# A change to a kernel

A Trainium2 kernel in raw Bass. Each change is traced through the code before it is run; then its result is given, and at the end why.

## The inputs

From the reference program:

~~~python
kernel_name = 'mk_hybrid_d1_jaxref_r4_ea9ce1'
~~~

The reference program's inputs, by name, type and shape:

~~~text
L0_attn_a_x: float32 [4, 1024, 512]
L0_attn_a_in_proj_w: float32 [2192, 512]
L0_attn_a_conv_w: float32 [1152, 4]
L0_attn_a_conv_b: float32 [1152]
L0_attn_a_dt_bias: float32 [16]
L0_attn_a_A_log: float32 [16]
L0_attn_a_D: float32 [16]
L0_attn_a_norm_w: float32 [1024]
L0_attn_a_out_proj_w: float32 [512, 1024]
L0_attn_b_in_proj_w: float32 [512, 2368]
L0_attn_b_conv_w: float32 [1280, 4]
L0_attn_b_conv_b: float32 [1280]
L0_attn_b_A_log: float32 [64]
L0_attn_b_D: float32 [64]
L0_attn_b_dt_bias: float32 [64]
L0_attn_b_norm_w: float32 [1024]
L0_attn_b_out_proj_w: float32 [1024, 512]
L0_ffn_in_gamma: float32 [512]
L0_ffn_in_beta: float32 [512]
L0_ffn_agg_w: float32 [512, 512]
L0_ffn_agg_b: float32 [512]
L0_ffn_pn_gamma: float32 [512]
L0_ffn_pn_beta: float32 [512]
L0_ffn_d1_w: float32 [512, 2048]
L0_ffn_d1_b: float32 [2048]
L0_ffn_d2_w: float32 [2048, 512]
L0_ffn_d2_b: float32 [512]
L0_ffn_bc_w: float32 [512, 512]
L0_ffn_bc_b: float32 [512]
L0_ffn_gate_w: float32 [512, 512]
L0_ffn_gate_b: float32 [512]
L0_ffn_out_gamma: float32 [512]
L0_ffn_out_beta: float32 [512]
~~~

## The kernel

This version passes the check below. Parts that the changes do not touch are left out, as marked.

~~~python
from contextlib import ExitStack
import concourse.bass as bass
from concourse import mybir
F32 = mybir.dt.float32
F32R = mybir.dt.float32r
BF16 = mybir.dt.bfloat16
ALU = mybir.AluOpType
ACT = mybir.ActivationFunctionType
P = 128
DM = 512
KD = DM // P
E = 1024
# ... lines 13 to 15 left out
SUP = 256
NSUP = TOK // SUP
SUP_PER_BATCH = SEQ // SUP
TAPS = 4
HALO = TAPS - 1
LN_EPS = 1e-5
FLOOR = -104.0
FREE = 2
# ... lines 24 to 36 left out
    for _ in range(count):
# ... lines 38 to 50 left out
        self.tag, self.H, self.HP, self.N = tag, heads, head_dim, state
# ... lines 52 to 56 left out
        self.rows = P
# ... lines 58 to 69 left out
def arenas(nc, ctx):
    words = {"w": KD * (2 * E + 2 * P + 64), "cv": 10 * SUP, "pre": 10 * (HALO + SUP), "z": KE * SUP, "x": 4 * DM}
    return {k: ctx.enter_context(nc.sbuf_tensor(f"shared_{k}", [P, n], F32)) for k, n in words.items()}
# ... lines 73 to 107 left out
class FirstNorm:
# ... lines 109 to 113 left out
    def on_vector(self, dve, link):
# ... lines 115 to 120 left out
        self.nc.vector.tensor_scalar(ln_v[:], mv[:, :, 1], LN_EPS, None, ALU.add).then_inc(self.var_ready, 1)
# ... lines 122 to 129 left out
class FirstGroup:
# ... lines 131 to 135 left out
    def on_vector(self, dve, link):
        stats, mv = self.norm["stats"], self.norm["mv"]
        dve.wait_ge(self.x_loaded, 16)
        for t in range(4):
            ins = self.nc.vector.bn_stats(stats[:, t, :], self.x_in[:, t, :])
        link(ins)
        for t in range(4):
            ins = self.nc.vector.bn_aggr(mv[:, t, :], stats[:, t, :])
        ins.then_inc(self.stats_ready, 1)
    def on_gpsimd(self, pool):
# ... lines 146 to 148 left out
        self.nc.gpsimd.tensor_scalar(v_in[:], mv[:, :, 1], LN_EPS, None, ALU.add).then_inc(self.scale_chain, 1)
# ... lines 150 to 153 left out
    def on_scalar(self, act):
        shift, r_in = self.norm["shift"], self.norm["r_in"]
        act.wait_ge(self.shift_ready, 1)
        for t in range(4):
            self.nc.scalar.activation(self.x_in[:, t, :], self.x_in[:, t, :], ACT.Identity, bias=shift[:, t:t + 1],
                                      scale=r_in[:, t:t + 1]).then_inc(self.x1_ready, 1)
def build_constants(nc, ctx, ffn_w, mixers, weights, arena, mixer_signals, x_src, warm_bank):
    def sb(name, shape, dt=F32):
        return ctx.enter_context(nc.sbuf_tensor(name, shape, dt))
    c = {}
    c["ident"] = sb("ident", [P, P])
    c["tri_le"] = sb("tri_le", [P, P])
    c["tri_gt"] = sb("tri_gt", [P, P])
    c["ones"] = sb("ones", [P, P])
# ... lines 168 to 174 left out
    c["of_head"] = sb("of_head", [P, 8])
    c["low_row"], c["sign_row"] = sb("low_row", [P, 1]), sb("sign_row", [P, 1])
    c["l_row"], c["s_row"] = sb("l_row", [P, 1]), sb("s_row", [P, 1])
# ... lines 178 to 190 left out
    made, built = (ctx.enter_context(nc.semaphore(n)) for n in ("const_made", "const_built"))
    first_norm = FirstNorm(nc, c, arena, mixers[0], mixer_signals)
    with nc.Block() as block:
        @block.sync
        def _(sp):
# ... lines 196 to 199 left out
        def _(act):
# ... lines 201 to 205 left out
        def _(pool):
            k = [0]
            def step(ins):
                ins.then_inc(made, 1)
                k[0] += 1
                pool.wait_ge(made, k[0])
# ... lines 212 to 236 left out
        def _(pe):
            pe.wait_ge(made, c["ident_steps"])
            keep_running(nc, warm_bank, c["ident"], 14)
        @block.vector
        def _(dve):
            dve.wait_ge(made, c["steps"])
            nc.vector.tensor_reduce(c["of_head"][:], hd[:].rearrange("p o e c -> p (o e) c"), mybir.AxisListType.X, ALU.add).then_inc(built, 1)
            nc.vector.tensor_reduce(c["low_row"][:], low[:].rearrange("p a b -> p (a b)"), mybir.AxisListType.X, ALU.add
                                    ).then_inc(built, 1)
            nc.vector.tensor_reduce(c["l_row"][:], lrow[:].rearrange("p a b -> p (a b)"), mybir.AxisListType.X, ALU.add
                                    ).then_inc(built, 1)
            nc.vector.tensor_reduce(c["quad_row"][:], c["ident"][:].rearrange("p (q e) -> p e q", e=32)[:, 0:1, :],
                                    mybir.AxisListType.X, ALU.add).then_inc(built, 1)
            dve.wait_ge(built, 4)
            nc.vector.tensor_scalar(c["sign_row"][:], c["low_row"][:], -2.0, 1.0, ALU.mult, ALU.add).then_inc(built, 1)
            nc.vector.tensor_scalar(c["s_row"][:], c["l_row"][:], -1.0, 1.0, ALU.mult, ALU.add).then_inc(built, 1)
            dve.wait_ge(built, 6)
            count = [6]
            def link(ins):
                count[0] += 1
                ins.then_inc(built, 1)
                dve.wait_ge(built, count[0])
            first_norm.on_vector(dve, link)
    return c
def mixer_phase(nc, sig, before, cfg, c, arena, later, psum, x_src, x_dst, w):
    H, HP, N, NS = cfg.H, cfg.HP, cfg.N, cfg.slots
# ... lines 263 to 271 stand in the diff
    ctx = ExitStack()
    with ctx:
        def sb(name, shape, dt=F32):
            return ctx.enter_context(nc.sbuf_tensor(f"{cfg.tag}_{name}", shape, dt))
        x_in, w_in = mixer_inputs(arena, cfg)
        w_out = sb("w_out", [P, KE, DM])
        conv_w, conv_b, norm_w, dt_bias, a_log, d_skip = (c["vectors"][cfg.tag][k] for k in (
# ... lines 279 to 285 stand in the diff
        xnT = sb("xnT", [P, KD, SUP])
        pre = cut(arena["pre"], 0, NB, HALO + SUP)
        cv = cut(arena["cv"], 0, NB, SUP)
        xs = sb("xs", [P, KE, SUP])
        bcs = sb("bcs", [P, 2, SUP])
        z_raw = cut(arena["z"], 0, KE, SUP)
        zs = sb("zs", [P, KE, SUP])
        raw, sp_e = sb("raw", [P, 2, H]), sb("sp_e", [P, 2, H])
        dt = sb("dt", [P, 2, H])
        a_step = sb("a_step", [P, 2, H])
# ... lines 296 to 308 stand in the diff
        state = sb("state", [P, E // 2]) if FOLD else sb("state", [P, E])
        e_fold = sb("e_fold", [P, 2, H // 2]) if FOLD else None
# ... lines 311 to 316 left out
        work, seg, ybank = psum["work"], psum["seg"], psum["y"]
# ... lines 318 to 341 left out
        xt_full = sig("xt_full")
        xt_ready = sig("xt_ready")
        bt_ready = sig("bt_ready")
        aa_ready = sig("aa_ready")
        xdt_done = sig("xdt_done")
        cs3_ready = sig("cs3_ready")
        hilo_ready = sig("hilo_ready")
# ... lines 349 to 354 stand in the diff
        kept = sig("kept")
        folded = sig("folded")
        y1_ready = sig("y1_ready")
        skip_done = sig("skip_done")
        y1x_ready = sig("y1x_ready")
        xw_ready = sig("xw_ready")
        dec_done = sig("dec_done")
        state_ready = sig("state_ready")
        seg_full = sig("seg_full")
        seg_taken = sig("seg_taken")
# ... lines 365 to 378 left out
        b_and_g = ["BG"] if FOLD else ["BT", "GT"]
        def state_steps(j):
            return [f"state{j}"] if FOLD else [f"state{j}a", f"state{j}b"]
        def head(prev, nxt):
# ... lines 383 to 420 left out
            return steps
        def unit_bank(p, k):
# ... lines 423 to 430 stand in the diff
            return (j * NS + s) % DECAYS
        def is_use(step):
            return not step.startswith(("seg", "ydiag", "ident", "xT"))
# ... lines 434 to 439 left out
        class Section:
# ... lines 441 to 445 left out
            def bank(self, name):
                return work[(self.parity + self.uses.index(name)) % 2]
        FIRST = len(pro_steps)
# ... lines 449 to 452 left out
        def first():
# ... lines 454 to 502 left out
        with nc.Block() as block:
            @block.sync
            def _(sp):
# ... lines 506 to 568 left out
            def _(pe):
                def project(dst, col, m):
                    for k in range(KD):
                        mm = nc.tensor.matmul(dst, w_in[:, k, col:col + m], xnT[:, k, :],
# ... lines 573 to 578 stand in the diff
                    return mm
                def use(name, sec):
# ... lines 581 to 587 left out
                    bank = sec.bank(name)
# ... lines 589 to 639 left out
                    elif name[:5] == "state":
                        j = int(name[5])
                        pe.wait_ge(xw_ready, FREE + 2 * i + j + 1)
# ... lines 643 to 667 left out
                def state_part(j, sec):
# ... lines 669 to 671 left out
                    for part in range(2):
                        cols = slice(part * 256, part * 256 + 256)
                        first = nc.tensor.matmul(sec.bank(f"yoff{j}a")[:, cols], bcs[0:N, 1, j * P:(j + 1) * P],
# ... lines 675 to 677 left out
                        second = nc.tensor.matmul(sec.bank(f"yoff{j}b")[:, cols], bcs[N:P, 0, j * P:(j + 1) * P],
                                                  state[N:P, cols], start=True, stop=True)
                    first.then_inc(work_full, 1)
                    second.then_inc(work_full, 1)
                def x_turn(i, k):
# ... lines 683 to 685 left out
                    if k == 0:
                        pe.wait_ge(seg_taken, FREE + 2 * i * NS)
                    for q in range(4):
                        mm = nc.tensor.transpose(x_bank(k)[:, q * P:(q + 1) * P],
                                                 xs[:, half * 4 + q, j * P:(j + 1) * P], ident[:])
                    mm.then_inc(xt_full, 1)
                def seg_unit(tile, p, xt_last=None):
                    pe.wait_ge(lhs_ready, tile + 1)
                    pe.wait_ge(rhs_ready[p // 2], tile + 1)
# ... lines 695 to 700 stand in the diff
                                              rhs[p // 2][r:r + 32, 4 * half:4 * half + 4, :].rearrange("p h l -> p (h l)"),
                                              start=True, stop=True)
                        if k % 2 == 1:
# ... lines 704 to 723 stand in the diff
                    pe.wait_ge(y1x_ready, FREE + tile + 1)
                    pe.wait_ge(yz_done, FREE + 2 * tile)
                    if not cfg.gate_first:
                        pe.wait_ge(sq_done, FREE + 2 * tile)
                    for b in range(KE):
                        mm = nc.tensor.matmul(ybank[:, b * P:(b + 1) * P], y1[:, b * P:(b + 1) * P], ident[:],
                                              start=(b % 4 == 0), stop=False, is_transpose=True,
                                              skip_group_check=True)
                    mm.then_inc(y1_added, 1)
                def run(sec, steps):
                    for name in steps:
# ... lines 735 to 743 left out
                        else:
# ... lines 745 to 748 left out
                            else:
                                if s == "0":
                                    pe.wait_ge(xdt_done, FREE + 2 * sec.i + j + 1)
# ... lines 752 to 767 left out
            def _(act):
                steps = Steps()
                def link(ins):
                    ins.then_inc(a_chain, 1)
# ... lines 772 to 781 left out
                def block_copy(sec, b):
# ... lines 783 to 786 left out
                    bank = sec.bank(f"blk{b}")
                    nc.scalar.copy(pre[0:m, b, HALO:], bank[0:m, 0:SUP])
                    nc.scalar.activation(cv[0:m, b, :], bank[0:m, 0:SUP], ACT.Identity, bias=conv_b[0:m, b:b + 1],
                                         scale=conv_w[0:m, b, TAPS - 1:TAPS]).then_inc(tap_ready, 1)
# ... lines 791 to 796 left out
                def silus(sec):
                    n = sec.n
                    act.wait_ge(conv_done, FREE + (n + 1) * NB)
                    act.wait_ge(xt_ready, FREE + 4 * n)
                    for j in range(2):
                        tokens = slice(j * P, (j + 1) * P)
                        nc.scalar.activation(xs[:, :, tokens], cv[:, 0:KE, tokens], ACT.Silu).then_inc(silu_done, 1)
                    act.wait_ge(y1_ready, FREE + 4 * n)
                    if FOLD:
                        nc.scalar.activation(bcs[:, 0, :], cv[:, KE, :], ACT.Silu)
                        nc.scalar.activation(bcs[0:N, 1, :], cv[N:P, KE, :], ACT.Silu).then_inc(silu_done, 1)
                    else:
                        nc.scalar.activation(bcs[:], cv[:, KE:NB, :], ACT.Silu).then_inc(silu_done, 1)
                def gate_silu(i):
                    act.wait_ge(yz_done, FREE + 4 * i)
                    act.wait_ge(z_ready, FREE + 6 * i + 6)
                    nc.scalar.activation(zs[:], z_raw[:], ACT.Silu, scale=cfg.gate_scale
                                         ).then_inc(zs_done, 1)
                    nc.scalar.preload_act_table_set(EXP_LN_TABLE)
                def xt_copy(sec, k):
                    j, half = divmod(k, 2)
# ... lines 818 to 824 stand in the diff
                    act.wait_ge(work_full, sec.full(b_and_g[0]))
                    act.wait_ge(state_ready, FREE + 4 * sec.i)
                    nc.scalar.copy(bt[:].rearrange("p j n -> p (j n)"), sec.bank(b_and_g[0])[:, 0:2 * N]
                                   ).then_inc(bt_ready, 1)
                def sums_exp(i):
                    act.wait_ge(cs3_ready, i + 1)
                    act.wait_ge(dec_done, FREE + 2 * i)
                    act.wait_ge(y1_ready, FREE + 4 * i)
                    nc.scalar.activation(e3[:], cs3[:], ACT.Exp).then_inc(e3_ready, 1)
                def slot_bound(sec, j, s):
# ... lines 835 to 846 stand in the diff
                        cols = slice(half * 4, half * 4 + 4)
                        act.wait_ge(yz_done, FREE + 2 * tile + half + 1)
                        if half == 0:
                            act.wait_ge(rs_ready, FREE + tile)
                        src = yz[:, cols, :] if cfg.gate_first else \
                            ybank[:, half * 512:(half + 1) * 512].rearrange("p (b t) -> p b t", b=4)
                        nc.scalar.activation(sq[:, cols, :], src, ACT.Square).then_inc(sq_done, 1)
                def out_rsqrt(tile):
# ... lines 855 to 857 left out
                    nc.scalar.activation(rr[:], rr[:], ACT.Exp, scale=-0.5).then_inc(r1_ready, 1)
# ... lines 859 to 1020 left out
            def _(dve):
                steps = Steps()
                def link(ins):
                    ins.then_inc(v_chain, 1)
                    dve.wait_ge(v_chain, steps.next())
                def norm_stats(n):
# ... lines 1027 to 1032 left out
                    nc.vector.tensor_scalar(ln_v[:], mv[:, :, 1], LN_EPS, None, ALU.add).then_inc(var_ready, 1)
# ... lines 1034 to 1039 left out
                def dt_raw(sec):
                    dve.wait_ge(work_full, sec.full("dt"))
                    nc.vector.tensor_tensor(raw[:], sec.bank("dt")[:, 0:2 * H].rearrange("p (j h) -> p j h", j=2),
                                            dt_bias[:].unsqueeze(1).to_broadcast([P, 2, H]), ALU.add
                                            ).then_inc(raw_ready, 1)
                    dve.wait_ge(raw_ready, FREE + sec.n + 1)
                    nc.vector.scalar_tensor_tensor(out=sp_e[:], in0=raw[:], scalar=-1.0, in1=raw[:],
# ... lines 1047 to 1052 stand in the diff
                                                 ALU.mult))
                    link(nc.vector.tensor_scalar(a_step[:], a_step[:], -1.0, FLOOR, ALU.mult, ALU.max))
                    link(nc.vector.tensor_tensor(a_step[:], a_step[:], a_high[:].unsqueeze(1).to_broadcast([P, 2, H]),
                                                 ALU.mult))
                def conv_blocks(sec, group):
                    dve.wait_ge(tap_ready, FREE + sec.n * NB + group[-1] + 1)
                    for t in range(HALO):
                        for b in group:
                            m = cfg.blocks[b][1]
                            ins = nc.vector.scalar_tensor_tensor(
                                out=cv[0:m, b, :], in0=pre[0:m, b, t:t + SUP], scalar=conv_w[0:m, b, t:t + 1],
                                in1=cv[0:m, b, :], op0=ALU.mult, op1=ALU.add)
                            if t == HALO - 1:
                                ins.then_inc(conv_done, 1)
                            else:
                                ins.then_inc(v_chain, 1)
# ... lines 1069 to 1077 left out
                def keep_column(sec):
                    n = sec.n
                    dve.wait_ge(kept, FREE + n)
                    k = c["keep"][:, n:n + 1] if isinstance(n, int) else c["keep"][:, bass.ds(n, 1)]
                    nc.vector.tensor_scalar(kcol[:], ones[:, 0:1], k, None, ALU.mult).then_inc(kcol_ready, 1)
                def next_decays(sec):
                    n = sec.n
                    dve.wait_ge(hilo_ready, FREE + 2 * n)
                    steps4 = a_step[:].rearrange("p j (g e) -> p (j g) e", e=8).unsqueeze(2).to_broadcast(
                        [P, 2 * NS, 2, 8])
                    for d in range(ND):
                        rows4 = aa[:, d].rearrange("p j g a e -> p (j g) a e")
                        nc.vector.tensor_scalar(rows4[:, :, 0:2, :], steps4, FLOOR, None, ALU.max)
                        ins = nc.vector.tensor_scalar(rows4[:, :, 2:4, :], steps4, FLOOR, -1.0, ALU.max, ALU.mult)
                    ins.then_inc(aa_ready, 1)
                def make_xdt(sec, j):
# ... lines 1094 to 1110 stand in the diff
                def sums(sec):
                    dve.wait_ge(work_full, sec.full("sums"))
                    dve.wait_ge(e3_ready, FREE + sec.n)
                    nc.vector.tensor_copy(cs3[:].rearrange("p a j h -> p (a j h)"), sec.bank("sums")[:, 0:6 * H]
                                          ).then_inc(cs3_ready, 1)
                def masked_gt(sec):
                    dve.wait_ge(work_full, sec.full(b_and_g[-1]))
# ... lines 1118 to 1125 stand in the diff
                    sums_of = sec.bank(f"small{j}")[0:R, 0:NSET * P]
                    flat = [t[0:R].rearrange("p k l -> p (k l)") for t in (hi, parts)]
                    link(nc.vector.tensor_scalar(flat[0], sums_of, c["sign_row"][0:R], None, ALU.mult))
                    nc.vector.scalar_tensor_tensor(out=flat[1], in0=sums_of, scalar=c["low_row"][0:R],
                                                   in1=flat[0].bitcast(F32), op0=ALU.mult, op1=ALU.add
                                                   ).then_inc(hilo_ready, 1)
                def exponent_sides(tile):
                    flat = [t[0:R].rearrange("p k l -> p (k l)") for t in (parts, l_side)]
                    dve.wait_ge(hilo_ready, FREE + tile + 1)
# ... lines 1135 to 1145 stand in the diff
                    for q in range(2):
                        name = f"yoff{j}" + "ab"[q]
                        dve.wait_ge(work_full, sec.full(name))
                        if q == 0:
                            if j == 0:
                                dve.wait_ge(kept, FREE + sec.i + 1)
                            dve.wait_ge(e3_ready, FREE + sec.i + 1)
                            dve.wait_ge(y1_added, FREE + tile)
                        hh = H // 2
                        nc.vector.tensor_tensor(y1[:, q * 512:(q + 1) * 512].rearrange("p (h q) -> p h q", h=hh),
                                                sec.bank(name)[:, :].rearrange("p (h q) -> p h q", h=hh),
                                                e3[:, 0, j, q * hh:(q + 1) * hh].unsqueeze(2).to_broadcast([P, hh, HP]),
                                                ALU.mult).then_inc(y1_ready, 1)
                def slot_mult(sec, j, s):
                    tile = 2 * sec.i + j
# ... lines 1161 to 1168 stand in the diff
                    dve.wait_ge(dec_done, FREE + tile + 1)
                    if FOLD:
                        dve.wait_ge(work_full, sec.full(f"state{j}"))
                        nc.vector.tensor_tensor(state[:], state[:], sec.bank(f"state{j}")[:, :], ALU.add
# ... lines 1173 to 1180 left out
                def gate(sec, j, halves=(0, 1)):
# ... lines 1182 to 1184 left out
                    for half in halves:
                        dve.wait_ge(ydiag_done, FREE + 2 + tile * NS + (half + 1) * (NS // 2))
                        cols = slice(half * 4, half * 4 + 4)
                        nc.vector.tensor_tensor(yz[:, cols, :],
                                                ybank[:, half * 512:(half + 1) * 512].rearrange("p (b t) -> p b t", b=4),
                                                zs[:, cols, j * P:(j + 1) * P], ALU.mult).then_inc(yz_done, 1)
                def square_sums(sec, name):
                    dve.wait_ge(work_full, sec.full(name))
                    nc.vector.tensor_copy(rs[:], sec.bank(name)[:, 0:P]).then_inc(rs_ready, 1)
# ... lines 1194 to 1200 left out
                def out_add(sec, name, i, j):
                    dve.wait_ge(res_loaded[j], 16 * i + 16)
                    dve.wait_ge(work_full, sec.full(name))
                    nc.vector.scalar_tensor_tensor(out=x_res[:, j, :], in0=sec.bank(name)[:, :], scalar=rr[:],
                                                   in1=x_res[:, j, :], op0=ALU.mult, op1=ALU.add
                                                   ).then_inc(out_done, 1)
                def norm_into_w_out():
                    dve.wait_ge(out_loaded, 16)
                    dve.wait_ge(c["norm_loaded"][cfg.tag], 16)
                    for k in range(KE):
                        ins = nc.vector.tensor_scalar(w_out[:, k, :], w_out[:, k, :], norm_w[:, k:k + 1], None, ALU.mult)
                    ins.then_inc(w_out_ready, 1)
                def supertile(sec, prev, nxt):
# ... lines 1214 to 1225 stand in the diff
                    slot_mult(sec, 0, 1)
                    if prev:
                        out_add(sec, "pout", i - 1, 1)
# ... lines 1229 to 1350 left out
                nc.vector.memset(xdt[:], 0.0)
# ... lines 1352 to 1355 left out
                halo(sec)
                norm_stats(1)
# ... lines 1358 to 1363 stand in the diff
                per = 2 + 3 + 3 + 2 + 2 * NB + 4
                with dve.Fori(0, NSUP - 3) as r:
# ... lines 1366 to 1376 left out
                out_add(sec, "pout", NSUP - 1, 1)
            @block.gpsimd
# ... lines 1379 to 1387 stand in the diff
                def tile_steps(i, j, ln=None):
                    tile = 2 * i + j
                    if NSET == 2:
                        second_rhs(tile)
                    pool.wait_ge(e3_ready, FREE + i + 1)
                    if j == 0:
                        pool.wait_ge(kcol_ready, i + 1)
                        nc.gpsimd.tensor_tensor(e3[:, 0:3:2, 0, :], e3[:, 0:3:2, 0, :],
# ... lines 1396 to 1401 stand in the diff
                                rows, heads = slice(q * N, (q + 1) * N), slice(q * H // 2, (q + 1) * H // 2)
                                one = ones[rows, 0:H].rearrange("p (j h) -> p j h", j=2)
                                ins = nc.gpsimd.tensor_tensor(e_fold[rows], e3[rows, 2, :, heads], one, ALU.mult)
                            ins.then_inc(folded, 1)
                            pool.wait_ge(folded, FREE + i + 1)
                    pool.wait_ge(xt_ready, FREE + 4 * i + 2 * j + 2)
                    nc.gpsimd.tensor_tensor(skip[:].rearrange("p (h q) -> p h q", h=H),
                                            xt[:, j, :].rearrange("p (h q) -> p h q", h=H),
                                            d_skip[:].unsqueeze(2).to_broadcast([P, H, HP]), ALU.mult
                                            ).then_inc(skip_done, 1)
# ... lines 1412 to 1427 stand in the diff
                    pool.wait_ge(xw_ready, FREE + tile + 1)
                    by_head = state[:].rearrange("p (h q) -> p h q", q=HP)
                    decays = e_fold[:, j, :] if FOLD else e3[:, 2, j, :]
                    nc.gpsimd.tensor_tensor(by_head, by_head,
                                            decays.unsqueeze(2).to_broadcast([P, H // 2 if FOLD else H, HP]), ALU.mult
# ... lines 1433 to 1440 stand in the diff
                tile_steps(0, 1, ln=None if NP > 1 else 2)
                with pool.Fori(0, NSUP - 3) as r:
# ... lines 1443 to 1448 left out
def ffn_phase(nc, sig, before, tag, c, arena, following, psum, x_src, x_dst, w):
# ... lines 1450 to 1455 left out
    GT = NT * P
# ... lines 1457 to 1461 left out
    PLACES = ("mean", "var", "d1", "hid", "d2", "col")
    FIRST = (1, 1, 1)
    PRODUCTS = [(1, 3, 1, 1, 1, 1), (0, 1, 1, 1, 2, 1), (0, 1, 1, 1, 2, 1), (1, 3, 1, 1, 2, 1)]
# ... lines 1465 to 1471 left out
    with ctx:
        def sb(name, shape, dt=F32):
            return ctx.enter_context(nc.sbuf_tensor(f"{tag}_{name}", shape, dt))
# ... lines 1475 to 1503 left out
        seg, ybank, work = psum["seg"], psum["y"], psum["work"]
# ... lines 1505 to 1533 left out
        with nc.Block() as block:
            @block.sync
            def _(sp):
# ... lines 1537 to 1578 left out
            def _(pe):
# ... lines 1580 to 1598 left out
                made = [0]
# ... lines 1600 to 1698 left out
            def _(act):
                def norm(n, t):
# ... lines 1701 to 1704 left out
                    nc.scalar.activation(x1[:, t, :], x_in[n % 2][:, t, :], ACT.Identity, bias=shift[:, t:t + 1],
                                         scale=r_in[:, t:t + 1]).then_inc(x1_ready, 1)
# ... lines 1707 to 1721 left out
                def keep_logits(step, places):
                    first = sum(FIRST) + sum(map(sum, PRODUCTS[:step])) + sum(PRODUCTS[step][:PLACES.index(places[0])])
                    past = first + sum(PRODUCTS[step][PLACES.index(x)] for x in places)
# ... lines 1725 to 1971 left out
def build(nc, out, **a):
# ... lines 1973 to 1981 left out
    with ExitStack() as ctx:
        psum = {
            "work": [ctx.enter_context(nc.psum_tensor(f"work{k}", [P, 512], F32)) for k in range(2)],
            "seg": [ctx.enter_context(nc.psum_tensor(f"seg{k}", [P, 1024], F32)) for k in range(2)],
            "y": ctx.enter_context(nc.psum_tensor("y", [P, 1024], F32)),
# ... lines 1987 to 2021 left out
~~~

## The check

Each version is built for the chip and then run in the instruction-level simulator with its race detector on. The run must end, and the outputs must be finite and agree with the reference within bounds. A version can fail by a data race, a semaphore race, a deadlock, NaN or inf, wrong values, a read of memory that it has not written, or a refusal by the build. The simulator fills memory that was never written with NaN and refuses most reads of bytes that still belong to an earlier tile.

## Change 1, to the kernel above

~~~diff
--- before.py
+++ after.py
@@ -263,9 +263,12 @@
     NB = len(cfg.blocks)
     NSET, R, ND = cfg.sets, cfg.rows, cfg.copies
     FOLD = 2 * N == P
-    PADDED = HP < 32
+    PAIRED = HP < 32
     DECAYS, NP = 4, NS // 2
     GCOL = 2 * N if FOLD else 0
+    HALF = P // 2
+    WIDE = P + HALF if PAIRED else P
+    SLOT = 4 * WIDE if PAIRED else 8 * P
     ident, tri_le, tri_gt, ones = c["ident"], c["tri_le"], c["tri_gt"], c["ones"]
     xs_src = x_src.rearrange("(s j p) d -> s p j d", p=P, j=2)
     tile_src, tile_dst = (x.rearrange("(t p) d -> t p d", p=P) for x in (x_src, x_dst))
@@ -279,7 +282,9 @@
             "conv_w", "conv_b", "norm_w", "dt_bias", "A_log", "D"))
         small_loaded = c["vectors_loaded"][cfg.tag]
         a_low, a_high = sb("a_low", [P, H]), sb("a_high", [P, H])
-        lhs, rhs = sb("lhs", [P, 2, P], F32R), [sb(f"rhs{k}", [P, 8, P], F32R) for k in range(2)]
+        RHS = 4 if PAIRED else 8
+        lhs = sb("lhs", [P, NSET, 2, P], F32R) if PAIRED else sb("lhs", [P, NSET, P], F32R)
+        rhs = [sb(f"rhs{k}", [P, RHS, P], F32R) for k in range(NSET)]
         x_res = sb("x_res", [P, 2, DM])
         stats, mv, ln_v, ln_r = (c["norm"][k] for k in ("stats", "mv", "ln_v", "ln_r"))
         xn = cut(arena["x"], 2 * DM, 2, DM)
@@ -296,13 +301,18 @@
         aa = sb("aa", [P, ND, 2, NS, 4, 8])
         xt = sb("xt", [P, 2, E])
         bt = sb("bt", [P, 2, N])
-        xdt = sb("xdt", [P, 2, H // 2, 48]) if PADDED else sb("xdt", [P, 2, H, HP])
+        xdt = sb("xdt", [P, 2, 2, H // 2, 32]) if PAIRED else sb("xdt", [P, 2, H, HP])
+        dte = sb("dte", [P, 2, H]) if PAIRED else None
+        if PAIRED:
+            tri_pair, of_pair = sb("tri_pair", [P, WIDE]), sb("of_pair", [P, 4])
+            odd_even, by_two = sb("odd_even", [P, 2]), sb("by_two", [P, 2, 2])
+            s_side, l_rows = sb("s_side", [P, 2]), sb("l_rows", [P, 2])
         cs3 = sb("cs3", [P, 3, 2, H])
         e3 = sb("e3", [P, 3, 2, H])
-        gt = sb("gt", [P, 2, P])
+        gt = sb("gt", [P, 2, WIDE])
         hi = sb("hi", [P, NSET, P], F32R)
         parts, l_side = sb("parts", [P, NSET, P]), sb("l_side", [P, NSET, P])
-        decay = sb("decay", [P, DECAYS, 8, P])
+        decay = sb("decay", [P, DECAYS, SLOT])
         y1 = sb("y1", [P, E])
         skip = sb("skip", [P, E])
         xw = sb("xw", [P, E])
@@ -349,6 +359,7 @@
         gt_ready = sig("gt_ready")
         l_side_ready = sig("l_side_ready")
         rhs_ready = [sig("rhs0_ready"), sig("rhs1_ready")]
+        pair_made, dte_ready = sig("pair_made"), sig("dte_ready")
         lhs_ready = sig("lhs_ready")
         e3_ready = sig("e3_ready")
         kcol_ready = sig("kcol_ready")
@@ -423,8 +434,11 @@
             if ND > 1:
                 return k // 2, k % 2, 32 * (2 * (k % 2) + k // 2)
             return 4 * (p // 2) + k, p % 2, 32 * k
+        def pair_half(p, k):
+            return (p + k) % 2
         def x_bank(k):
             return seg[k // 2][:, (k % 2) * 512:(k % 2 + 1) * 512]
+        PAIR_STEPS = 11
         Z_ORDER = ["z0a", "z0b", "z1", "z2", "zza", "zzb"]
         Z_BLOCKS = {"z0a": (0,), "z0b": (1,), "z1": (2, 3), "z2": (4, 5), "zza": (6,), "zzb": (7,)}
         def slot_buffer(j, s):
@@ -573,6 +587,18 @@
                                               start=(k == 0), stop=(k == KD - 1))
                     return mm
                 def b_times_c(bank):
+                    if PAIRED:
+                        for j in range(2):
+                            first, second = (slice(j * P + c * HALF, j * P + (c + 1) * HALF) for c in range(2))
+                            for o in range(2):
+                                rows = slice(o * HALF, (o + 1) * HALF)
+                                nc.tensor.matmul(bank[rows, j * WIDE:j * WIDE + P], bcs[0:N, 0, first],
+                                                 bcs[0:N, 1, j * P:(j + 1) * P], start=True, stop=True)
+                            for o in range(2):
+                                rows = slice(o * HALF, (o + 1) * HALF)
+                                mm = nc.tensor.matmul(bank[rows, j * WIDE + P:(j + 1) * WIDE], bcs[0:N, 0, second],
+                                                      bcs[0:N, 1, second], start=True, stop=True)
+                        return mm
                     for j in range(2):
                         mm = nc.tensor.matmul(bank[:, GCOL + j * P:GCOL + (j + 1) * P], bcs[0:N, 0, j * P:(j + 1) * P],
                                               bcs[0:N, 1, j * P:(j + 1) * P], start=True, stop=True)
@@ -695,6 +721,20 @@
                     pe.wait_ge(seg_taken, FREE + tile * NS + 2 * p)
                     if xt_last is not None:
                         pe.wait_ge(xt_ready, FREE + 4 * xt_last + 4)
+                        if PAIRED:
+                            pe.wait_ge(xdt_done, FREE + 2 * xt_last + 2)
+                    if PAIRED:
+                        for c in range(2):
+                            cols, past = slice(c * P, c * HALF + P), slice(c * HALF, P)
+                            for k in range(4):
+                                r, first = 32 * k, 2 * pair_half(p, k)
+                                mm = nc.tensor.matmul(
+                                    x_bank(k)[:, 0:2 * WIDE].rearrange("p (e l) -> p e l", e=2)[:, :, cols],
+                                    lhs[r:r + 32, p // 2, c, :], rhs[p // 2][r:r + 32, first:first + 2, past],
+                                    start=True, stop=True)
+                                if c == 1 and k % 2 == 1:
+                                    mm.then_inc(seg_full, 1)
+                        return
                     for k in range(4):
                         slot, half, r = unit_bank(p, k)
                         mm = nc.tensor.matmul(seg[k // 2][:, (k % 2) * 512:(k % 2 + 1) * 512], lhs[r:r + 32, p // 2, :],
@@ -704,20 +744,25 @@
                             mm.then_inc(seg_full, 1)
                 def ydiag_slot(tile, j, s):
                     pe.wait_ge(m_ready, FREE + tile * NS + s + 1)
-                    if PADDED:
-                        for e in range(2):
-                            slot, odd, _ = unit_bank(s // 2, 2 * (s % 2) + e)
-                            for q in range(4):
-                                mm = nc.tensor.matmul(ybank[32 * q:32 * q + 32, slot * P:(slot + 1) * P],
-                                                      xdt[:, j, 4 * slot + q, 16 * odd:16 * odd + 32],
-                                                      decay[:, slot_buffer(j, s), 4 * e + q, :],
-                                                      start=False, stop=True, skip_group_check=True)
+                    d = decay[:, slot_buffer(j, s)]
+                    if PAIRED:
+                        for c in range(2):
+                            for e in range(2):
+                                k = 2 * (s % 2) + e
+                                slot = unit_bank(s // 2, k)[0]
+                                for pair in range(2):
+                                    q = 2 * pair_half(s // 2, k) + pair
+                                    at = (2 * e + pair) * WIDE
+                                    mm = nc.tensor.matmul(ybank[32 * q:32 * q + 32, slot * P + c * HALF:(slot + 1) * P],
+                                                          xdt[:, j, c, 4 * slot + q, :],
+                                                          d[:, at + c * P:at + P + c * HALF],
+                                                          start=False, stop=True, skip_group_check=True)
                     else:
                         for b in range(4):
                             for q in range(2):
                                 mm = nc.tensor.matmul(ybank[64 * q:64 * q + 64, (4 * s + b) * P:(4 * s + b + 1) * P],
                                                       xdt[:, j, 8 * s + 2 * b + q, :],
-                                                      decay[:, slot_buffer(j, s), 4 * q + b, :],
+                                                      d[:, (4 * q + b) * P:(4 * q + b + 1) * P],
                                                       start=False, stop=True, skip_group_check=True)
                     mm.then_inc(ydiag_done, 1)
                 def ident_add(tile):
@@ -818,7 +863,10 @@
                     act.wait_ge(xt_full, 4 * sec.i + k + 1)
                     if k == 0:
                         act.wait_ge(skip_done, FREE + 2 * sec.i)
-                        act.wait_ge(xdt_done, FREE + 2 * sec.i)
+                        if PAIRED:
+                            act.wait_ge(xw_ready, FREE + 2 * sec.i)
+                        else:
+                            act.wait_ge(xdt_done, FREE + 2 * sec.i)
                     nc.scalar.copy(xt[:, j, half * 512:(half + 1) * 512], x_bank(k)
                                    ).then_inc(xt_ready, 1)
                 def bt_copy(sec):
@@ -835,12 +883,15 @@
                     tile = 2 * sec.i + j
                     act.wait_ge(seg_full, tile * NS + s + 1)
                     act.wait_ge(ydiag_done, FREE + 2 + tile * NS + s - 3)
-                    nc.scalar.activation(decay[:, slot_buffer(j, s)].rearrange("p h l -> p (h l)"),
-                                         seg[s % 2][:, :], ACT.Relu, scale=-1.0).then_inc(seg_taken, 1)
+                    d, src = decay[:, slot_buffer(j, s)], seg[s % 2][:, :]
+                    if PAIRED:
+                        d = d.rearrange("p (h l) -> p h l", h=2)
+                        src = src.rearrange("p (h l) -> p h l", h=2)[:, :, 0:2 * WIDE]
+                    nc.scalar.activation(d, src, ACT.Relu, scale=-1.0).then_inc(seg_taken, 1)
                 def slot_exp(sec, j, s):
                     tile = 2 * sec.i + j
                     act.wait_ge(seg_taken, FREE + tile * NS + s + 1)
-                    d = decay[:, slot_buffer(j, s)].rearrange("p h l -> p (h l)")
+                    d = decay[:, slot_buffer(j, s)]
                     nc.scalar.activation(d, d, ACT.Exp, scale=-1.0).then_inc(exp_done, 1)
                 def square(tile, halves=(0, 1)):
                     for half in halves:
@@ -1047,6 +1098,8 @@
                                                    op0=ALU.mult, op1=ALU.min).then_inc(nabs_ready, 1)
                 def dt_finish(sec):
                     dve.wait_ge(sp_ready, sec.n + 1)
+                    if PAIRED:
+                        dve.wait_ge(dte_ready, FREE + sec.n)
                     link(nc.vector.scalar_tensor_tensor(out=dt[:], in0=raw[:], scalar=0.0, in1=sp_e[:],
                                                         op0=ALU.max, op1=ALU.add))
                     link(nc.vector.tensor_tensor(a_step[:], dt[:], a_low[:].unsqueeze(1).to_broadcast([P, 2, H]),
@@ -1094,17 +1147,21 @@
                     i = sec.i
                     if j == 0:
                         dve.wait_ge(ydiag_done, FREE + 2 + 2 * i * NS)
-                        dve.wait_ge(xw_ready, FREE + 2 * i)
-                    dve.wait_ge(xt_ready, FREE + 4 * i + 2 * j + 2)
-                    if PADDED:
-                        xt4 = xt[:, j, :].rearrange("p (h o q) -> p h o q", o=2, q=HP)
+                        if not PAIRED:
+                            dve.wait_ge(xw_ready, FREE + 2 * i)
+                    if PAIRED:
+                        dve.wait_ge(xt_full, 4 * i + 2 * j + 2)
+                        xt4 = seg[j][:, :].rearrange("p (h o q) -> p h o q", o=2, q=HP)
                         dt4 = dt[:, j, :].rearrange("p (h o) -> p h o", o=2)
-                        for odd in range(2):
-                            ins = nc.vector.tensor_tensor(xdt[:, j, :, 32 * odd:32 * odd + HP], xt4[:, :, odd, :],
-                                                          dt4[:, :, odd:odd + 1].to_broadcast([P, H // 2, HP]),
-                                                          ALU.mult)
+                        for o in range(2):
+                            for c in range(2):
+                                tokens = slice(c * HALF, (c + 1) * HALF)
+                                ins = nc.vector.tensor_tensor(
+                                    xdt[o * HALF:(o + 1) * HALF, j, c, :, HP * o:HP * o + HP], xt4[tokens, :, o, :],
+                                    dt4[tokens, :, o:o + 1].to_broadcast([HALF, H // 2, HP]), ALU.mult)
                         ins.then_inc(xdt_done, 1)
                     else:
+                        dve.wait_ge(xt_ready, FREE + 4 * i + 2 * j + 2)
                         nc.vector.tensor_tensor(xdt[:, j], xt[:, j, :].rearrange("p (h q) -> p h q", h=H),
                                                 dt[:, j, :].unsqueeze(2).to_broadcast([P, H, HP]), ALU.mult
                                                 ).then_inc(xdt_done, 1)
@@ -1118,8 +1175,9 @@
                     if FOLD:
                         dve.wait_ge(bt_ready, FREE + sec.i + 1)
                     dve.wait_ge(m_ready, FREE + 2 * sec.i * NS)
-                    nc.vector.tensor_tensor(gt[:], sec.bank(b_and_g[-1])[:, GCOL:GCOL + 2 * P].rearrange("p (j l) -> p j l", j=2),
-                                            tri_le[:].unsqueeze(1).to_broadcast([P, 2, P]), ALU.mult
+                    mask = tri_pair if PAIRED else tri_le
+                    nc.vector.tensor_tensor(gt[:], sec.bank(b_and_g[-1])[:, GCOL:GCOL + 2 * WIDE].rearrange("p (j l) -> p j l", j=2),
+                                            mask[:].unsqueeze(1).to_broadcast([P, 2, WIDE]), ALU.mult
                                             ).then_inc(gt_ready, 1)
                 def small_sums(sec, j):
                     dve.wait_ge(work_full, sec.full(f"small{j}"))
@@ -1135,11 +1193,19 @@
                     dve.wait_ge(exp_done, FREE + tile * NS)
                     nc.vector.tensor_scalar(flat[1], flat[0], c["l_row"][0:R], c["s_row"][0:R], ALU.mult, ALU.add
                                             ).then_inc(l_side_ready, 1)
-                    nc.vector.tensor_scalar(lhs[0:R, 0:NSET, :].rearrange("p k l -> p (k l)"), flat[0],
-                                            c["s_row"][0:R], c["l_row"][0:R], ALU.mult, ALU.add).then_inc(lhs_ready, 1)
+                    if PAIRED:
+                        by_chunk = parts[:].rearrange("p k (c s) -> p k c s", c=2)
+                        for o in range(2):
+                            ins = nc.vector.tensor_scalar(lhs[:, :, :, o * HALF:(o + 1) * HALF], by_chunk,
+                                                          s_side[:, o:o + 1], l_rows[:, o:o + 1], ALU.mult, ALU.add)
+                        ins.then_inc(lhs_ready, 1)
+                    else:
+                        nc.vector.tensor_scalar(lhs[0:R, 0:NSET, :].rearrange("p k l -> p (k l)"), flat[0],
+                                                c["s_row"][0:R], c["l_row"][0:R], ALU.mult, ALU.add).then_inc(lhs_ready, 1)
                     dve.wait_ge(l_side_ready, tile + 1)
-                    nc.vector.tensor_tensor(rhs[0][0:R], l_side[0:R, 0].unsqueeze(1).to_broadcast([R, 8, P]),
-                                            c["of_head"][0:R].unsqueeze(2).to_broadcast([R, 8, P]), ALU.mult
+                    of = of_pair if PAIRED else c["of_head"]
+                    nc.vector.tensor_tensor(rhs[0][0:R], l_side[0:R, 0].unsqueeze(1).to_broadcast([R, RHS, P]),
+                                            of[0:R].unsqueeze(2).to_broadcast([R, RHS, P]), ALU.mult
                                             ).then_inc(rhs_ready[0], 1)
                 def from_state(sec, j):
                     tile = 2 * sec.i + j
@@ -1161,8 +1227,8 @@
                     dve.wait_ge(exp_done, FREE + tile * NS + s + 1)
                     if s == 0 and j == 0:
                         dve.wait_ge(gt_ready, sec.i + 1)
-                    d = decay[:, slot_buffer(j, s)]
-                    nc.vector.tensor_tensor(d, d, gt[:, j].unsqueeze(1).to_broadcast([P, 8, P]), ALU.mult
+                    d = decay[:, slot_buffer(j, s)].rearrange("p (h l) -> p h l", l=WIDE)
+                    nc.vector.tensor_tensor(d, d, gt[:, j].unsqueeze(1).to_broadcast([P, SLOT // WIDE, WIDE]), ALU.mult
                                             ).then_inc(m_ready, 1)
                 def state_add(sec, j):
                     tile = 2 * sec.i + j
@@ -1214,12 +1280,15 @@
                     i = sec.i
                     masked_gt(sec)
                     make_xdt(sec, 0)
+                    if PAIRED:
+                        make_xdt(sec, 1)
                     if prev:
                         square_sums(sec, "prs")
                     from_state(sec, 0)
                     if prev:
                         rms_var(sec, "prt")
-                    make_xdt(sec, 1)
+                    if not PAIRED:
+                        make_xdt(sec, 1)
                     slot_mult(sec, 0, 0)
                     if prev:
                         out_scale(2 * i - 1)
@@ -1358,6 +1427,8 @@
                 norm_apply(1)
                 sums(sec)
                 small_sums(sec, 0)
+                if PAIRED:
+                    dve.wait_ge(pair_made, PAIR_STEPS)
                 exponent_sides(0)
                 supertile(first(), False, True)
                 base = steps.section(0)
@@ -1379,9 +1450,26 @@
             def _(pool):
                 def second_rhs(tile):
                     pool.wait_ge(l_side_ready, tile + 1)
-                    nc.gpsimd.tensor_tensor(rhs[1][:], l_side[:, 1].unsqueeze(1).to_broadcast([P, 8, P]),
-                                            c["of_head"][:].unsqueeze(2).to_broadcast([P, 8, P]), ALU.mult
+                    nc.gpsimd.tensor_tensor(rhs[1][:], l_side[:, 1].unsqueeze(1).to_broadcast([P, 4, P]),
+                                            of_pair[:].unsqueeze(2).to_broadcast([P, 4, P]), ALU.mult
                                             ).then_inc(rhs_ready[1], 1)
+                def pair_constants():
+                    count = [0]
+                    def made(ins):
+                        count[0] += 1
+                        ins.then_inc(pair_made, 1)
+                        pool.wait_ge(pair_made, count[0])
+                    lower, upper = slice(0, HALF), slice(HALF, P)
+                    for rows, at, src in ((lower, 0, tri_le[lower, 0:HALF]), (lower, HALF, tri_le[lower, HALF:P]),
+                                          (lower, P, tri_le[lower, 0:HALF]), (upper, 0, tri_le[upper, HALF:P]),
+                                          (upper, HALF, ones[upper, 0:HALF]), (upper, P, tri_le[upper, HALF:P])):
+                        made(nc.gpsimd.tensor_tensor(tri_pair[rows, at:at + HALF], src, ones[rows, 0:HALF], ALU.mult))
+                    head = c["of_head"][:].rearrange("p (o a b) -> p o a b", o=2, a=2)
+                    made(nc.gpsimd.tensor_tensor(of_pair[:], c["of_head"][:, 0:4], c["of_head"][:, 4:8], ALU.add))
+                    made(nc.gpsimd.tensor_tensor(by_two[:], head[:, :, 0, :], head[:, :, 1, :], ALU.add))
+                    made(nc.gpsimd.tensor_tensor(odd_even[:], by_two[:, :, 0], by_two[:, :, 1], ALU.add))
+                    made(nc.gpsimd.tensor_tensor(s_side[:], odd_even[:], c["s_row"][:].to_broadcast([P, 2]), ALU.mult))
+                    made(nc.gpsimd.tensor_tensor(l_rows[:], odd_even[:], c["l_row"][:].to_broadcast([P, 2]), ALU.mult))
                 def norm_rsqrt(m):
                     pool.wait_ge(var_ready, m + 1)
                     nc.gpsimd.tensor_tensor(ln_r[:], ln_v[:], c["root"][:], ALU.pow).then_inc(r0_ready, 1)
@@ -1396,6 +1484,8 @@
                                                 kcol[:].unsqueeze(2).to_broadcast([P, 2, H]), ALU.mult
                                                 ).then_inc(kept, 1)
                         pool.wait_ge(kept, FREE + i + 1)
+                        if PAIRED:
+                            nc.gpsimd.tensor_tensor(dte[:], dt[:], e3[:, 1], ALU.mult).then_inc(dte_ready, 1)
                         if FOLD:
                             pool.wait_ge(dec_done, FREE + tile)
                             for q in range(2):
@@ -1412,16 +1502,15 @@
                     pool.wait_ge(y1_ready, FREE + 2 * tile + 2)
                     pool.wait_ge(skip_done, FREE + tile + 1)
                     nc.gpsimd.tensor_tensor(y1[:], y1[:], skip[:], ALU.add).then_inc(y1x_ready, 1)
-                    pool.wait_ge(xdt_done, FREE + tile + 1)
                     pool.wait_ge(state_ready, FREE + 2 * tile)
-                    if PADDED:
-                        xw4 = xw[:].rearrange("p (h o q) -> p h o q", o=2, q=HP)
-                        e4 = e3[:, 1, j, :].rearrange("p (h o) -> p h o", o=2)
-                        for odd in range(2):
-                            ins = nc.gpsimd.tensor_tensor(xw4[:, :, odd, :], xdt[:, j, :, 32 * odd:32 * odd + HP],
-                                                          e4[:, :, odd:odd + 1].to_broadcast([P, H // 2, HP]), ALU.mult)
-                        ins.then_inc(xw_ready, 1)
+                    if PAIRED:
+                        pool.wait_ge(dte_ready, FREE + i + 1)
+                        nc.gpsimd.tensor_tensor(xw[:].rearrange("p (h q) -> p h q", h=H),
+                                                xt[:, j, :].rearrange("p (h q) -> p h q", h=H),
+                                                dte[:, j, :].unsqueeze(2).to_broadcast([P, H, HP]), ALU.mult
+                                                ).then_inc(xw_ready, 1)
                     else:
+                        pool.wait_ge(xdt_done, FREE + tile + 1)
                         nc.gpsimd.tensor_tensor(xw[:].rearrange("p (h q) -> p h q", h=H), xdt[:, j],
                                                 e3[:, 1, j, :].unsqueeze(2).to_broadcast([P, H, HP]), ALU.mult
                                                 ).then_inc(xw_ready, 1)
@@ -1433,8 +1522,10 @@
                                             ).then_inc(dec_done, 1)
                     if ln is not None:
                         norm_rsqrt(ln)
-                for s in (skip_done, y1x_ready, dec_done, kept, xw_ready, folded):
+                for s in (skip_done, y1x_ready, dec_done, kept, xw_ready, folded, dte_ready):
                     pool.sem_inc(s, FREE)
+                if PAIRED:
+                    pair_constants()
                 norm_rsqrt(1)
                 pool.wait_ge(small_loaded, 16 * 5)
                 tile_steps(0, 0, ln=2 if NP > 1 else None)
~~~

### Trace

1. Hunks in order, with what each touches.
 - Constants: `PADDED` becomes `PAIRED`; `HALF`=64, `WIDE`=192, `SLOT`=768 when paired.
 - Buffers: `lhs`, `rhs`, `xdt`, `gt` and `decay` are reshaped. `dte`, `tri_pair`, `of_pair`, `odd_even`, `by_two`, `s_side` and `l_rows` are new.
 - Semaphores `pair_made` and `dte_ready`; helper `pair_half`; `PAIR_STEPS = 11`.
 - PE: `b_times_c`, `seg_unit`, `ydiag_slot`.
 - ACT: `xt_copy` wait, relu view, exp view.
 - DVE: `dt_finish` wait, `make_xdt` reading `seg`, `masked_gt`, `exponent_sides`, `slot_mult`, order in `supertile`, wait on `pair_made`.
 - Pool: `second_rhs`, `pair_constants`, `dte`, `xw` from `xt`, waits moved.

2. Configuration. Paired means HP=16, so H=64; `slot = 4*(p//2)+k` with slots 0..7 gives NS=8, NP=4, two sets. `b_times_c` writes at column `j*WIDE`, while `masked_gt` reads from `GCOL`. Would a folded paired mixer mismatch? The weight arena holds `2 * E + 2 * P + 64` columns, which fits exactly N=128 with H=64. That points to GCOL=0 for the paired mixer. The config lines are left out, so this is an inference.

3. `b_times_c`: columns 0:128 for j=0 hold tokens 0..63 against all l, on rows 0:64 and 64:128; columns 128:192 hold tokens 64..127 against l 64..127. For j=1 columns run 192..383, inside 512. Every byte `masked_gt` reads is written. Each matmul is a complete `start=True, stop=True` product, and by the Trainium skill's PSUM page a first matmul clears bits and not data, so neighbours survive.

4. Mask: lower rows get tri, `tri_le[lower, HALF:P]` (all ones), tri; upper rows get `tri_le[upper, HALF:P]`, ones, the same tri. Both halves match the layout of step 3. Six calls plus five are 11 increments, equal to `PAIR_STEPS`. Each `made` waits, and DVE waits for 11 before `exponent_sides(0)` and hence before the first mask read. The sources come from the constants block. Inputs on Pool share their start partition.

5. Decay exponents: `of_head` column 4*o+e names head 2e+o, as the old `4 * half` slice and `4 * slot + q` show. `of_pair[:, e]` adds columns e and e+4: pair e. `odd_even` adds the four columns of one parity. `lhs[..., c, o*64+s]` is parts*s_side+l_rows, so output partition o*64+s sums only rows of parity o, and `rhs` keeps only pair e. The product is head 2e+o, source token c*64+s. Correct.

6. `seg_unit`, p=0: k=0 takes pairs 0,1; k=1 pairs 2,3; p=1 swaps them, so p=0,1 cover slots 0..3 fully, and p=2,3 cover 4..7. Output c=0 is `[128,2,128]`, moving `[32,2,128]`; c=1 is cols 128:192, moving 64:128. The four row groups write four different banks, so row tiles do not share a bank. `seg_full` rises at k=1 and k=3 of c=1, after both pieces of the two banks; PE matmuls finish in program order. Two increments per p match NS=8.

7. Relu reads `[:, :, 0:384]` of each bank into two runs of 384: the bank tails 384..511, which `seg_unit` does not write, are not read. `at = (2*e+pair)*192` finds the same pair; c=1 reads at+128..at+192 into `slot*P+64`. For s=0, e=1: k=1, slot 1, q=2 or 3. For s=15//2=7: p=3, k=2 or 3, slots 6 and 7. Channels 128*slot+32*q+16*o agree with head 8*slot+2*q+o. Both chunks accumulate with `start=False` over the transposed `y1`, as the old matmuls did.

8. `xdt`: writes cover rows of o, columns 16*o..16*o+15; the complement must be zero. `nc.vector.memset(xdt[:], 0.0)` covers the whole new shape. A call has output partitions 64:128 from inputs 0:64; both inputs start together, and one input only is in PSUM, as the VectorE limit needs. Shapes are `[64,32,16]` throughout.

9. Does anything overwrite `seg` while DVE reads it? The first seg unit with `xt_last` now waits `xdt_done, FREE + 2 * xt_last + 2` besides `xt_ready`, so both readers finish. Writers are awaited by `xt_full, 4 * i + 2 * j + 2`: 2 for seg[0], 4 for seg[1]. Closed for writes.

10. Do ACT's `xt_copy` and DVE's `make_xdt` meet in one bank? Both now start after `xt_full`; the DVE wait on `xt_ready` moved to the unpaired branch. No printed wait orders the two reads. The Trainium skill's PSUM page says two engines on one bank and quadrant collide, reads included. The old BG bank had `dve.wait_ge(bt_ready, ...)` between its ACT and DVE reads; that could equally serve to release the bank. Two reads of unchanged bytes cannot change a value in a plain memory-race model. This is the open risk: a hazard on the chip, and a failure here only if the check treats read against read as a bank conflict.

11. `dte`: Pool reads `dt` after `e3_ready` i+1, which lies behind `dt_finish(i)` through `sums`. `dt_finish(n)` waits `FREE + sec.n`, so the dte of n-1 has read `dt`. For n=0 the Pool `sem_inc` supplies FREE. `xw` waits `dte_ready FREE+i+1`. The next `dte` write follows the Pool wait on `xw_ready` of the last tile. `sums_exp` waits `dec_done`, behind `xw_ready`, so `e3` is safe. `kept` alters rows 0 and 2 of `e3`, not row 1.

12. `xt` is now read by `xw`; `xt_copy` waits `xw_ready FREE+2*i`, all earlier tiles. Could that lock? `silus(i)` on ACT already waits `y1_ready FREE+4*i`; xw of tile 2i-1 then needs only earlier state adds and skip. No cycle appears. The removed waits on `xw_ready` before `make_xdt` and `xdt_done` before `xw` have lost their shared data, as `xw` no longer reads `xdt`. `ydiag_done` still guards `xdt` reuse.

13. New cycle through `xdt_done`? PE's first seg unit needs both `make_xdt`; DVE needs `masked_gt` first, hence the GT product. `supertile` now runs `make_xdt(sec, 1)` before `square_sums`, so DVE reaches it without `prs`. The PE step list is left out; whether GT precedes the seg unit is not shown, and no printed line places it after.

14. `v_chain` count `per` is untouched: no linked instruction is added. Loop variables `c` are local and those functions use no `c[...]`. Space: decay -4096, rhs -4096, xdt +4096, lhs +1024, gt +512, dte +512, tri_pair +768 bytes, small ones under 100: it shrinks.

15. Indexing, constants, write orderings and reuse guards close. The riskiest new access is DVE reading `seg[j]`: its overwrite is closed by `pe.wait_ge(xdt_done, FREE + 2 * xt_last + 2)`, leaving only the read-read bank meeting of step 10 and the unseen PE order of step 13. A pass is the likelier forecast, with a bank conflict the main rival.

Verdict before the run: it passes the check (chance of passing: 66 in 100).

### Result

The version failed with a data race.

~~~text
PsumBankConflict: PSUM bank conflict (core 0): DVE READ(seg0) and the earlier Activation READ(seg0) both use PSUM bank 2, partitions 0-31, and nothing orders them: the earlier instruction is Activation instruction #1037 and engine DVE is only synchronized with Activation instructions through #1036.
Prior Instruction I-7562 : ACT TensorCopy wait:S[m_xw_ready]>=2 out=[dt.float32@b_xt_set:[[2048, 128], [1, 512]]] in=[dt.float32@seg0_set:[[1024, 128], [1, 512]]]  update:S[m_xt_ready]++1
Current Instruction I-8500 : DVE TensorTensor wait:S[m_xt_full]>=2 out=[dt.float32@b_xdt_set:[[4096, 64], [32, 32], [1, 16]]] in=[dt.float32@seg0_set:[[1024, 64], [32, 32], [1, 16]], dt.float32@b_dt_set:[[128, 64], [2, 32], [0, 16]]] op=AluOpType.mult 
~~~

## Trying a fix

Step 10 found this: ACT `xt_copy` (I-7562) and DVE `make_xdt` (I-8500) both read `seg0`, bank 2, after only `xt_full`. DVE must wait for both ACT copies of `seg[j]`; the old `xt_ready` threshold counts exactly those, and `seg` stays the source.

~~~diff
--- before.py
+++ after.py
@@ -1152,4 +1152,5 @@
                     if PAIRED:
                         dve.wait_ge(xt_full, 4 * i + 2 * j + 2)
+                        dve.wait_ge(xt_ready, FREE + 4 * i + 2 * j + 2)
                         xt4 = seg[j][:, :].rearrange("p (h o q) -> p h o q", o=2, q=HP)
                         dt4 = dt[:, j, :].rearrange("p (h o) -> p h o", o=2)
~~~

`xt_ready` at `FREE + 4 * i + 2 * j + 2` means both copies out of `seg[j]` are finished; later ACT reads of it follow the PE write guarded by `xdt_done`. No count or buffer changes. The new risk is a deadlock: `make_xdt(sec, 1)` now stands before `rms_var`, so it would lock if the unseen ACT order put `out_rsqrt` before the last copies. A second hidden fault is possible, but a pass is likelier. Chance of passing: 80 in 100.

The patched version passed the check.

The run bears out the cause: the patched version passed the check. The added wait cures the fault and keeps `seg[j]` as source and the early `make_xdt(sec, 1)`. It gives up DVE reading a bank while ACT copies it; the kept `xt_full` wait is now redundant.

"after only `xt_full`" is false: I-7562 also waits on `xw_ready`. The forecast's deadlock risk was a guess at left-out ACT lines; the patched version was not run on a chip.

## Why change 1 failed

Two engines may not use one PSUM bank and 32-partition quadrant at once, reads included, as the Trainium skill's PSUM page states. Before the change `make_xdt` waited on `xt_ready` and read `xt` in SBUF, so ACT alone read these banks at that point. A chip would be harmed if the reads overlap: the page measured `PSUM_COLLISION` and mostly wrong data for two such reads.

The trace in hindsight. Step 10 found the exact pair and the missing order, then discounted it: "Two reads of unchanged bytes cannot change a value in a plain memory-race model." The PSUM page it had just cited says colliding readers mostly get wrong data, and the check counts the bank conflict as a data race.

The same step left the purpose of `dve.wait_ge(bt_ready, ...)` open. It stands under `if FOLD`, where BT and GT share bank BG, so it orders precisely an ACT read before a DVE read.

Step 9's write guard holds but says nothing on reads. Step 15 then ranked a certain missing order below a pass. Step 13's open question about PE order was not the failure; the patched version, with the early `make_xdt(sec, 1)` kept, shows no deadlock. The byte counts of step 14 recount correctly, to a net fall of 1224 bytes with the 56 bytes of small tiles.

To carry over. When a second engine is moved from an SBUF copy to reading the PSUM bank itself, look for a wait between it and the engine that still reads that bank in the same 32-partition quadrant. A shared wait on the producer does not order two readers, and the bank rule covers reads.
